# A change to a kernel

A Trainium2 kernel in raw Bass. Each change is traced through the code before it is run; then its result is given, and at the end why.

## The inputs

From the reference program:

~~~python
kernel_name = 'mk_decoder_postln_d1_seqx_r8_75a005'
~~~

The reference program's inputs, by name, type and shape:

~~~text
x: float32 [32, 64, 256]
ctx_2048: float32 [32, 64, 256]
L0_attn_Wq: float32 [256, 2048]
L0_attn_bq: float32 [2048]
L0_attn_Wc: float32 [256, 1]
L0_attn_bc: float32 [1]
L0_attn_Wk: float32 [256, 128]
L0_attn_bk: float32 [128]
L0_attn_Wv: float32 [256, 128]
L0_attn_bv: float32 [128]
L0_attn_Wlk: float32 [256, 2048]
L0_attn_blk: float32 [2048]
L0_attn_Wlv: float32 [256, 2048]
L0_attn_blv: float32 [2048]
L0_attn_qn_w: float32 [128]
L0_attn_kn_w: float32 [128]
L0_attn_sink_k: float32 [16, 128]
L0_attn_sink_v: float32 [16, 128]
L0_attn_Wo: float32 [2048, 256]
L0_attn_bo: float32 [256]
L0_xattn_Wh: float32 [2, 128, 128]
L0_xattn_wg_w: float32 [256, 256]
L0_xattn_wo_w: float32 [256, 256]
L0_xattn_gn_gamma: float32 [256]
L0_xattn_gn_beta: float32 [256]
L0_ffn_Wr: float32 [8, 256]
L0_ffn_Wg: float32 [8, 176, 256]
L0_ffn_Wu: float32 [8, 176, 256]
L0_ffn_Wd: float32 [8, 256, 176]
L0_ffn_Wsg: float32 [352, 256]
L0_ffn_Wsu: float32 [352, 256]
L0_ffn_Wsd: float32 [256, 352]
~~~

## The kernel

This version passes the check below. Parts that the changes do not touch are left out, as marked.

~~~python
from contextlib import ExitStack
import numpy as np
import concourse.bass as bass
from concourse import mybir
F32 = mybir.dt.float32
F32R = mybir.dt.float32r
BF16 = mybir.dt.bfloat16
U32 = mybir.dt.uint32
I32 = mybir.dt.int32
ALU = mybir.AluOpType
ACT = mybir.ActivationFunctionType
AX_X = mybir.AxisListType.X
P = 128
B, S, D = 32, 64, 256
TOK = B * S
TILES = TOK // P
KD = D // P
NH, HD = 16, 128
G = 4
ST = NH // G
STEPS = TILES * ST
GW = G * HD
BLK = 16
NC = S // BLK
NE_ = B * NC
# ... lines 26 to 31 left out
RH = D // HD
NE, EF, SF = 8, 176, 352
# ... lines 34 to 37 left out
CHUNKS = TILES // CH
CT = CH * P
PARTS = 3
# ... lines 41 to 47 stand in the diff
CW_BANKS = (4, 5, 6, 7, 0, 2, 1, 4)
EH = EF // 2
# ... lines 50 to 55 left out
XD = D + 2
# ... lines 57 to 64 left out
def wait(eng, sem, value):
    if not (isinstance(value, int) and value <= 0):
        eng.wait_ge(sem, value)
def carry(nc, stats):
    nc.vector.tensor_copy(stats[:, 101:102], stats[:, 0:1])
def program(nc, a, out, scratch):
    with ExitStack() as ctx:
        def sb(name, shape, dt=F32):
# ... lines 73 to 85 stand in the diff
            "rot_c": sb("rot_c", [P, 2, HD]),
            "rot_s": sb("rot_s", [P, 2, ROT]),
            "ckT": sb("ckT", [P, NE_]),
            "sink_rows": sb("sink_rows", [P, D]),
            "stats": sb("stats", [P, 128]),
            "w_parts": sb("w_parts", [P, CT], BF16),
            "wds_raw": sb("wds_raw", [P, 2, D]),
# ... lines 93 to 100 stand in the diff
        mem["routed_rows"] = routed_rows
        mem["cleared"] = ctx.enter_context(nc.semaphore("cleared"))
        mem["bo_loaded"] = ctx.enter_context(nc.semaphore("bo_loaded"))
        mem["sinks_placed"] = ctx.enter_context(nc.semaphore("sinks_placed"))
        mem["scattered"] = [ctx.enter_context(nc.semaphore(f"scattered{f}")) for f in range(CHUNKS)]
# ... lines 106 to 119 stand in the diff
def prologue(nc, a, scratch, mem, banks):
    w_split, wo, ident = mem["w_split"], mem["wo"], mem["ident"]
# ... lines 122 to 125 left out
    spare = arena[:, 8192:KEPT0]
    cw = mem["x1_flat"]
    late = arena[:, KEPT0:ARENA]
# ... lines 129 to 142 left out
    norm_w = late[:, 2240:2496].rearrange("p (k d) -> p k d", k=2)
    sink_vT = late[:, 2496:2512]
    blvT = late[:, 2512:2528]
    bv_c = late[:, 2528:2529]
    bc_b = late[:, 2529:2530]
    logit = late[:, 2530:2546]
    weight = late[:, 2546:2562]
    one = [late[:, 2562 + i:2563 + i] for i in range(6)]
    mask = late[:, 2568:2568 + G * NK]
# ... lines 152 to 158 stand in the diff
            mem["used"].append(handle.num)
            return handle
# ... lines 161 to 170 left out
        cw_ready, cw_by_act, cw_by_dve = sem("cw_ready"), sem("cw_by_act"), sem("cw_by_dve")
# ... lines 172 to 180 left out
        def _(sp):
            sp.dma_start(x_blk, a["x"].rearrange("(e r) d -> e r d", r=BLK)).then_inc(loaded_blk, 16)
            sp.dma_start(x_t, a["xT"].rearrange("(k p) n -> p k n", p=P)[:, :, 0:P]).then_inc(x_loaded, 16)
            sp.dma_start(wo[:, :, :], a["Wo"].rearrange("(h p) n -> p h n", p=P)).then_inc(loaded_wo, 16)
# ... lines 185 to 192 left out
            for g in range(ST):
                for i, name in enumerate(("bq", "blk")):
                    sp.dma_start(mem["qk_bias"][:, i, g * GW:(g + 1) * GW],
                                 a[name][:, g * GW:(g + 1) * GW].partition_broadcast(P)).then_inc(mem["bias_loaded"][min(g, 1)], 16)
# ... lines 197 to 202 stand in the diff
            act.dma_start(bc_b, a["bc"].partition_broadcast(P)).then_inc(loaded_blk, 16)
            for dst, src in ((sink_vT, a["sink_vT"]), (blvT, a["blvT"])):
                act.dma_start(dst, src).then_inc(loaded_sink, 16)
            act.dma_start(ident[:, :], a["ident"]).then_inc(ident_loaded, 16)
            act.dma_start(whT, a["WhT"].rearrange("h e d -> e h d")).then_inc(whT_loaded, 16)
            def high(i, k):
                src, hi, _ = halves_of(i, k)
                nc.scalar.activation(hi, src, ACT.Copy).then_inc(split_hi, 1)
# ... lines 211 to 218 stand in the diff
                             (wv6, a["Wv"].rearrange("(k p) n -> p k n", p=P)),
                             (bk_b, a["bk"].partition_broadcast(P)), (bv_c, a["bvT"])):
                act.dma_start(dst, src).then_inc(loaded_entry_w, 16)
            for dst, src in ((cos_e, a["cos_entry"]), (sin_e, a["sin_entry"]),
# ... lines 223 to 225 left out
                act.dma_start(dst, src).then_inc(loaded_const, 16)
# ... lines 227 to 233 left out
            nc.scalar.activation(entryT, banks[0][:, 0:KD * P].rearrange("p (k e) -> p k e", k=KD),
                                 ACT.Copy).then_inc(entryT_copied, 1)
            act.wait_ge(cv_raw, 1)
            nc.scalar.activation(cvT, banks[2][:, 0:P], ACT.Identity, bias=bv_c).then_inc(cvT_done, 1)
            for i in (0, 2):
                act.wait_ge(cw_ready, i + 1)
                nc.scalar.activation(cw[:, 2 * i * D:2 * (i + 1) * D], banks[CW_BANKS[i]][:, :], ACT.Copy,
                                     scale=0.5).then_inc(cw_by_act, 1)
# ... lines 242 to 244 left out
            for i in (4, 6, 7):
                act.wait_ge(cw_ready, i + 1)
                nc.scalar.activation(cw[:, 2 * i * D:2 * (i + 1) * D], banks[CW_BANKS[i]][:, :], ACT.Copy,
                                     scale=0.5).then_inc(cw_by_act, 1)
        @block.gpsimd
        def _(pool):
# ... lines 251 to 257 left out
            pool.dma_start(mem["sink_rows"][SINK0 + NH:SINK0 + SINKS, :], a["bo"]).then_inc(bo_loaded, 16)
# ... lines 259 to 261 left out
            nc.gpsimd.tensor_scalar(sink_l[:, SINK0:SINK0 + (lw + 1) * (NH - 1) + 1:lw + 1], sink_vT, 0.5, None,
                                    ALU.mult).then_inc(pool_own, 1)
            pool.wait_ge(pool_own, 5)
            nc.gpsimd.tensor_scalar(sink_l[:, lw - 1::lw], blvT, 0.5, None, ALU.mult).then_inc(sink_l_ready, 1)
# ... lines 266 to 270 left out
            nc.gpsimd.tensor_scalar(one[1], one[0], 1.0 / HD, RMS_EPS, ALU.mult, ALU.add).then_inc(pool_own, 1)
# ... lines 272 to 274 left out
        def _(dve):
# ... lines 276 to 286 left out
            nc.vector.tensor_scalar(logit, logit, one[3], None, ALU.subtract).then_inc(w_logits, 1)
# ... lines 288 to 292 left out
            for r in range(BLK):
                nc.vector.tensor_scalar(diag[:, r, :], ident[:, :], weight[:, r:r + 1], None, ALU.mult).then_inc(diag_ready, 1)
            def low(i, k):
                src, hi, lo = halves_of(i, k)
# ... lines 297 to 302 left out
            nc.vector.tensor_copy(mem["identb"][:, :], ident[:, :]).then_inc(identb_ready, 1)
# ... lines 304 to 336 left out
            nc.vector.tensor_tensor(rows, banks[3][SINK0:SINK0 + SINKS, 0:D], rows, ALU.add).then_inc(sink_rows_done, 1)
            for i in (1, 3, 5):
                dve.wait_ge(cw_ready, i + 1)
                nc.vector.tensor_scalar(cw[:, 2 * i * D:2 * (i + 1) * D], banks[CW_BANKS[i]][:, :], 0.5, None,
                                        ALU.mult).then_inc(cw_by_dve, 1)
# ... lines 342 to 347 left out
        def _(pe):
# ... lines 349 to 375 left out
            for i in range(NH // 2):
                if CW_BANKS[i] == 1:
                    pe.wait_ge(ck_sumsq, 1)
                if i == CW_AGAIN:
                    pe.wait_ge(cw_by_act, 1)
                nc.tensor.matmul(banks[CW_BANKS[i]][:, :], cvT, wo[:, 2 * i:2 * i + 2, :], start=True, stop=True).then_inc(cw_ready, 1)
            pe.wait_ge(sink_rows_done, 1)
            pe.wait_ge(ck_ready, 1)
            nc.tensor.transpose(banks[3][:, D:D + P], ck_rot, ident[:, :]).then_inc(ck_turned, 1)
            pe.wait_ge(cw_by_act, 2)
# ... lines 386 to 392 left out
def store_cw(eng, scratch, mem, half):
    to = scratch.rearrange("(b h c) n -> c b h n", h=NH, c=NC)
    cw = mem["x1_flat"].rearrange("p (h n) -> p h n", h=NH)
    cols = slice(half * NH // 2, (half + 1) * NH // 2)
    for c in range(NC):
        eng.dma_start(to[c, :, cols, :], cw[c::NC, cols, :]).then_inc(mem["cw_stored"], 16)
def attention(nc, a, scratch, mem, banks):
    cursor = [0]
    def carve(n):
        cursor[0] += n
        return mem["arena"][:, cursor[0] - n:cursor[0]]
    qk_b = carve(2 * GW)
    squares = carve(2 * GW)
    rot = [carve(2 * GW), carve(2 * GW)]
# ... lines 407 to 413 stand in the diff
    p_comp = carve(PC + NH)
    pcT = carve(P)
    cw_t = carve(D)
    x_t = carve(D).rearrange("p (k n) -> p k n", k=KD)
    x_res = carve(D)
    h_sb = carve(D)
    assert cursor[0] <= KEPT0
    cursor[0] = KEPT0
# ... lines 422 to 428 stand in the diff
    ss, inv = stats[:, 8:16], stats[:, 16:24]
    mx, sums, rsums = stats[:, 24:32], stats[:, 32:40], stats[:, 40:48]
    bn, mv, rstd, var_eps = stats[:, 48:54], stats[:, 54:56], stats[:, 56:57], stats[:, 57:58]
    ms = stats[:, 64:72]
    rms_eps, ln_eps = stats[:, 104:112], stats[:, 112:113]
    bank_q, bank_k, bank_v, bank_t0, bank_t1, bank_s, bank_p, bank_o = banks
    with ExitStack() as ctx:
        def sem(name):
            handle = ctx.enter_context(nc.semaphore(name))
            mem["used"].append(handle.num)
            return handle
# ... lines 440 to 443 left out
        q_turned, k_turned, qT_copied, kT_copied = sem("q_turned"), sem("k_turned"), sem("qT_copied"), sem("kT_copied")
        ck_placed, scored, maxed, s_shifted = sem("ck_placed"), sem("scored"), sem("maxed"), sem("s_shifted")
        exped, e_summed, e_recip, probs = sem("exped"), sem("e_summed"), sem("e_recip"), sem("probs")
        p_turned, pT_copied, ctx_ready, ctx_copied = sem("p_turned"), sem("pT_copied"), sem("ctx_ready"), sem("ctx_copied")
        x_loaded, res_loaded, cw_loaded = sem("x_loaded"), sem("res_loaded"), sem("cw_loaded")
        x_high, x_split = sem("x_high"), sem("x_split")
        pc_turned, pcT_copied, o_ready = sem("pc_turned"), sem("pcT_copied"), sem("o_ready")
# ... lines 451 to 456 stand in the diff
            return not isinstance(s0, int) or 0 <= s0 + g - lag < STEPS
        def tiles(eng, tile):
            tile(0, 0)
            tile(1, ST)
            with eng.Fori(2, TILES) as t:
                tile(t, t * ST)
            tile(TILES, STEPS)
        @block.sync
        def _(sp):
            xT = a["xT"].rearrange("(k p) (t n) -> t p k n", p=P, n=P)
            xr = a["x"].rearrange("(t p) d -> t p d", p=P)
            cwr = scratch.rearrange("(t r) n -> t r n", r=P)
            def at(view, t):
                return view[t] if isinstance(t, int) else view[bass.ds(t, 1)][0]
# ... lines 471 to 473 left out
            def rest(t):
                wait(sp, h_summed, t)
# ... lines 476 to 486 stand in the diff
            clear(0)
# ... lines 488 to 502 stand in the diff
                wait(pe, free, s)
                n = 0
                for k in range(KD):
                    for xs, part in ((x_hi, 0), (x_lo, 0), (x_hi, 1)):
                        last = nc.tensor.matmul(bank[:, :], xs[:, k, :], w_split[:, i, part, k, g * GW:(g + 1) * GW],
# ... lines 508 to 510 left out
            def tile(t, s0):
                for g in range(ST):
                    s = s0 + g
                    if isinstance(t, int) and t == 0 and g == 2:
# ... lines 515 to 537 stand in the diff
                            nc.tensor.matmul(bank_o[:, 0:D], pcT, cw_t, start=False, stop=False)
                            nc.tensor.matmul(bank_o[:, 0:D], sinkT[SINK0:SINK0 + SINKS, :],
                                             mem["sink_rows"][SINK0:SINK0 + SINKS, :], start=False,
                                             stop=True).then_inc(o_ready, 1)
                    if has(s0, g, 3):
# ... lines 543 to 549 left out
                        if g == 2:
                            nc.tensor.transpose(bank_p[0:PC + NH, 256:256 + P], p_comp, ident[:, :]).then_inc(pc_turned, 1)
                    if has(s0, g, 2):
                        wait(pe, s_shifted, s - 2)
                        wait(pe, kT_copied, s - 1)
                        wait(pe, qT_copied, s - 1)
# ... lines 556 to 567 left out
                    if has(s0, g, 3):
                        wait(pe, pT_copied, s - 2)
                        wait(pe, v_copied, s - 2)
                        wait(pe, qT_copied, min(s - 1, STEPS) if isinstance(s, int) else s - 1)
# ... lines 572 to 582 left out
        def _(act):
            def tile(t, s0):
# ... lines 585 to 597 stand in the diff
                            wait(act, pc_turned, t)
                        wait(act, ctx_ready, s - 3)
                        if isinstance(t, int) and t == 0 and g == 3:
                            act.wait_ge(zeroed, 5)
                        src = bank_p[:, 0:256].rearrange("p (a q) -> p a q", a=2)
# ... lines 603 to 607 left out
                        if g == 2:
                            wait(act, o_ready, t - 1)
                            for b in range(2):
                                nc.scalar.activation(pcT[b * PC:(b + 1) * PC, b * S:(b + 1) * S],
                                                     bank_p[0:PC, 256 + b * S:256 + (b + 1) * S], ACT.Copy)
                            nc.scalar.activation(sinkT[SINK0:SINK0 + NH, :], bank_p[PC:PC + NH, 256:256 + P],
                                                 ACT.Copy).then_inc(pcT_copied, 1)
                    if has(s0, g, 2):
                        wait(act, s_shifted, s - 1)
# ... lines 617 to 623 stand in the diff
                        for h in range(2 * G):
                            if h == G:
                                wait(act, k_biased, s + 1)
                            last = nc.scalar.activation(squares[:, h * HD:(h + 1) * HD], qk_b[:, h * HD:(h + 1) * HD], ACT.Square,
                                                        accum_out=ss[:, h:h + 1])
# ... lines 629 to 634 stand in the diff
            nc.vector.memset(pT, 0.0).then_inc(zeroed, 1)
            nc.vector.memset(pcT, 0.0).then_inc(zeroed, 1)
            nc.vector.memset(sinkT[SINK0:P, :], 1.0).then_inc(zeroed, 1)
            def split(t):
# ... lines 639 to 642 left out
                nc.vector.tensor_tensor(x_lo, x_t, x_hi.bitcast(F32), ALU.subtract).then_inc(x_split, 1)
            def tile(t, s0):
                for g in range(ST):
                    s = s0 + g
                    if g == 0 and has(s0, 0, 0) and not (isinstance(t, int) and t == 0):
                        split(t)
                    if has(s0, g, 1):
# ... lines 650 to 652 left out
                        rr = heads(r, 2 * G)[:, :, 0:ROT]
                        nc.vector.tensor_tensor(rr, rr, heads(rot_part, 2 * G), ALU.add).then_inc(rotated, 1)
# ... lines 655 to 660 stand in the diff
                        wait(dve, h_stats, t)
                        carry(nc, stats)
                        nc.vector.bn_aggr(mv, bn).then_inc(h_mv, 1)
                    if has(s0, g, 2):
# ... lines 665 to 671 left out
                        nc.vector.tensor_tensor(shifted[:, :, S:NK], sc[:, :, S:NK], over(mx[:, G:2 * G], NC + 1),
                                                ALU.subtract).then_inc(s_shifted, 1)
# ... lines 674 to 681 left out
                    if has(s0, g, 2):
# ... lines 683 to 690 left out
                        nc.vector.tensor_tensor(heads(p_loc, G), e_sb[:, :, 0:S], over(rsums[:, 0:G], S), ALU.mult)
                        if gg == 0:
                            wait(dve, pc_turned, t)
                        nc.vector.tensor_tensor(p_comp[:, gg * G * NC:(gg + 1) * G * NC].rearrange("p (h c) -> p h c", h=G),
# ... lines 695 to 700 stand in the diff
                                                ALU.add).then_inc(k_biased, 1)
                        wait(dve, k_turned, s - 1)
                        wait(dve, q_biased, s + 1)
                        wait(dve, k_biased, s + 1)
                        nc.vector.tensor_tensor(
# ... lines 706 to 715 stand in the diff
        def _(pool):
            pool.dma_start(ctx_sink := p_comp[:, 0:NH], a["sink_kT"]).then_inc(sinks_placed, 16)
# ... lines 718 to 721 left out
            def tile(t, s0):
                for g in range(ST):
                    s = s0 + g
                    if has(s0, g, 1):
# ... lines 726 to 729 left out
                        src = qk_b.rearrange("p (i h d) -> p i h d", i=2, h=G)
# ... lines 731 to 746 left out
                        nc.gpsimd.tensor_tensor(r, r, over(inv, HD), ALU.mult).then_inc(normed, 1)
                    if g == ST - 1 and has(s0, 0, ST):
                        rsqrt_var(t - 1)
                    if has(s0, g, 1):
                        gg = (g + ST - 1) % ST
                        tt = t if g else t - 1
                        src = (ckT_at(tt)).rearrange("p (b c) -> p b c", b=2)
# ... lines 754 to 758 left out
            def rsqrt_var(t):
                wait(pool, h_mv, t + 1)
                nc.gpsimd.tensor_tensor(var_eps, mv[:, 1:2], ln_eps, ALU.add).then_inc(var_ready, 1)
                wait(pool, var_ready, t + 1)
                nc.gpsimd.tensor_tensor(rstd, var_eps, neg_half[:, 0:1], ALU.pow).then_inc(rstd_ready, 1)
            tiles(pool, tile)
def mixing(nc, a, mem, psum):
    arena, x1, ident = mem["arena"], mem["x1"], mem["ident"]
# ... lines 767 to 771 left out
    def carve(n):
        cursor[0] += n
        assert cursor[0] <= ARENA - 2 * TILES * D
        return low[:, cursor[0] - n:cursor[0]]
    gT = [carve(D) for _ in range(2)]
    cT = [carve(RING * D).rearrange("p (h n) -> p h n", h=RH) for _ in range(2)]
    gram, wh = mem["gram"], mem["wh"]
# ... lines 779 to 783 left out
    wd_raw = mem["wo"][0:EH, :, :]
    wds_raw = [mem["wds_raw"][:, 0, :], mem["wds_raw"][:, 1, :], mem["sink_rows"][:, :]]
    gu, wd, wds, _ = ffn_weights(mem)
    wo_w, gamma, beta, wr, before = ffn_small(mem)
    b_xg = [psum[:, i * 512:(i + 1) * 512] for i in range(2)]
    b_v = [psum[:, (2 + i) * 512:(2 + i) * 512 + D] for i in range(2)]
    b_s = psum[:, 6 * 512:7 * 512]
    with ExitStack() as ctx:
# ... lines 792 to 797 stand in the diff
        s_closed, decayed, mix_ready = sem("s_closed"), sem("decayed"), sem("mix_ready")
        raw_loaded, ffn_hi, ffn_lo, wd_loaded = mem["raw_loaded"], sem("ffn_hi"), sem("ffn_lo"), sem("wd_loaded")
        wd_hi_ready, wds_high, small_loaded = sem("wd_hi_ready"), sem("wds_high"), sem("small_loaded")
        block = ctx.enter_context(nc.Block())
        quarter = {t0 + q: (kind, q) for kind, t0 in (("gate", 0), ("down", 5), ("up", 10)) for q in range(4)}
        def buffer(t):
            return first_ctx(mem) if t == 0 else cT[t // RING % 2][:, :, t % RING * P:(t % RING + 1) * P]
        def quarter_of(kind, part, q):
# ... lines 806 to 808 left out
            v = raw if part is None else gu[:, int(kind == "up"), part]
            return v[:, q // 2, q % 2 * FALL // 2:(q % 2 + 1) * FALL // 2]
        @block.sync
        def _(sp):
            cTv = a["ctxT"].rearrange("(h p) n -> p h n", p=P)
            def load(t0, n):
                sp.dma_start(cT[t0 // RING % 2][:, :, t0 % RING * P:(t0 % RING + n) * P],
# ... lines 816 to 823 stand in the diff
            for i in range(SFT):
                sp.dma_start(wds_raw[i][0:srows(i), :], a["down"][NE * EF + i * P:NE * EF + i * P + srows(i), :]).then_inc(wds_loaded, 16)
            sp.wait_ge(v_ready, RING)
            load(2 * RING, RING)
# ... lines 828 to 830 left out
            sp.wait_ge(v_ready, 2 * RING)
            load(3 * RING, RING)
            sp.dma_start(decay[0:S, :], a["decay"]).then_inc(decay_loaded, 16)
            for dst, src in ((wo_w, a["wo_w"].rearrange("(k p) n -> p k n", p=P)), *[(gb[:, k:k + 1], a[name][:, k * P:(k + 1) * P].rearrange("o p -> p o"))
                               for gb, name in ((gamma, "gn_gamma"), (beta, "gn_beta")) for k in range(KD)], (wr, a["WrT"].rearrange("(k p) e -> p k e", p=P)),
                             (before, a["before"].partition_broadcast(P))):
                sp.dma_start(dst, src).then_inc(small_loaded, 16)
# ... lines 838 to 850 stand in the diff
                        pe.wait_ge(mem["ctx_loaded"], 16)
                    else:
                        pe.wait_ge(cT_loaded[t // RING % 2], 16 * (t // (2 * RING) + 1))
                    for h in range(RH):
                        last = nc.tensor.matmul(b_xg[i][:, D + h * P:D + (h + 1) * P], gram[:, h, :], buffer(t)[:, h, :],
# ... lines 856 to 861 stand in the diff
                    last.then_inc(v_ready, 1)
                if t > 0:
                    wait(pe, xg_copied, t)
                    for b in range(2):
                        for h in range(RH):
                            c = h * P + b * S
                            last = nc.tensor.matmul(b_s[0:S, h * S:(h + 1) * S], gT[1 - i][:, c:c + S], x1T[:, t - 1, c:c + S],
# ... lines 869 to 874 stand in the diff
            for t in range(TILES):
                kind, q = quarter.get(t, (None, 0))
                if kind in ("gate", "up"):
                    act.wait_ge(raw_loaded, 16 * KD * (1 if kind == "gate" else 2))
                    nc.scalar.activation(quarter_of(kind, 0, q), quarter_of(kind, None, q), ACT.Copy).then_inc(ffn_hi, 1)
                wait(act, xg_ready, t + 1)
                nc.scalar.activation(x1T[:, t, :], b_xg[t % 2][:, 0:D], ACT.Copy)
                wait(act, s_added, t - 1)
                nc.scalar.activation(gT[t % 2], b_xg[t % 2][:, D:2 * D], ACT.Copy).then_inc(xg_copied, 1)
# ... lines 884 to 888 left out
        def _(dve):
            nc.vector.memset(mixT, 0.0).then_inc(zeroed, 1)
            nc.vector.memset(zero, 0.0).then_inc(zeroed, 1)
            for t in range(TILES):
                wait(dve, v_ready, t + 1)
                nc.vector.tensor_copy(v_all[:, t, :], b_v[t % 2]).then_inc(v_stored, 1)
                kind, q = quarter.get(t, (None, 0))
                if kind == "down":
                    dve.wait_ge(wd_loaded, 32)
                    nc.vector.tensor_copy(quarter_of(kind, 0, q), quarter_of(kind, None, q)).then_inc(wd_hi_ready, 1)
                elif kind is not None:
                    dve.wait_ge(ffn_hi, q + 1 + 4 * (kind == "up"))
                    nc.vector.tensor_tensor(quarter_of(kind, 1, q), quarter_of(kind, None, q),
                                            quarter_of(kind, 0, q).bitcast(F32), ALU.subtract).then_inc(ffn_lo, 1)
            dve.wait_ge(s_closed, 1)
            dve.wait_ge(decay_loaded, 16)
            nc.vector.tensor_tensor(mix[0:S, :], b_s[0:S, 0:RH * S], decay[0:S, :], ALU.mult).then_inc(decayed, 1)
# ... lines 906 to 910 left out
            dve.wait_ge(v_stored, TILES)
# ... lines 912 to 931 left out
RING = 4
# ... lines 933 to 946 left out
def feed_forward(nc, a, mem, psum, out, routed_rows, y_rows, f32r):
    arena, x1, ident, stats = mem["arena"], mem["x1"], mem["ident"], mem["stats"]
    x1_row = mem["x1_row"]
# ... lines 950 to 955 left out
    def carve(n):
        cursor[0] += n
        assert cursor[0] <= FFN_KEPT0
        return low[:, cursor[0] - n:cursor[0]]
# ... lines 960 to 969 left out
    wo_w, gamma, beta, wr, before = ffn_small(mem)
# ... lines 971 to 983 left out
    wg = mem["wg"]
# ... lines 985 to 1036 left out
    with ExitStack() as ctx:
        def sem(name):
            return ctx.enter_context(nc.semaphore(name))
        o_ready, o_stats, o_mv, o_neg, o_var, o_rstd, o_bias = [sem("o_" + n) for n in ("ready", "stats", "mv", "neg", "var", "rstd", "bias")]
        n_ready, n_turned, n_scaled, wy_ready, mixed = [sem(n) for n in ("n_ready", "n_turned", "n_scaled", "wy_ready", "mixed")]
        gate_ready, gate_stored = sem("gate_ready"), sem("gate_stored")
        h_ready, h_stats, h_mv, h_neg, h_var, h_rstd, h_bias = [sem("h_" + n) for n in ("ready", "stats", "mv", "neg", "var", "rstd", "bias")]
# ... lines 1044 to 1057 left out
        first_in, both_in, t_stats, t_mv, t_neg, t_var, t_rstd, t_bias, t_normed, stored = [
            sem("t_" + n) for n in ("first_in", "both_in", "stats", "mv", "neg", "var", "rstd", "bias", "normed", "stored")]
# ... lines 1060 to 1063 left out
        def has(b):
            return 0 <= b < NBLK
        @block.sync
        def _(sp):
            def load(b):
                wait(sp, ys_ready, b - XS + 1)
                r = sp.value_load(row_of[0:1, b:b + 1], min_val=0, max_val=ROWS - P)
                sp.dma_start(xs[b % XS], routed_rows[bass.ds(r, P), :]).then_inc(xs_loaded[b % XS], 16)
# ... lines 1072 to 1086 left out
            for q in range(CHUNKS):
# ... lines 1088 to 1090 left out
                sp.dma_start(o[:, q * CH:(q + 1) * CH, :], four(x1, q)).then_inc(stored, 16)
            sp.wait_ge(stored, 16 * CHUNKS)
        @block.tensor
        def _(pe):
# ... lines 1095 to 1136 left out
            def count(f):
# ... lines 1138 to 1146 left out
                src = seen if f else zero[:, 0:NE]
# ... lines 1148 to 1318 left out
        def _(act):
# ... lines 1320 to 1322 left out
            def norm(src, dst, buffers):
                _, _, rstd, _, bias = buffers
# ... lines 1325 to 1339 left out
            def norm_x2(f):
                act.wait_ge(h_bias, f + 1)
                norm(lambda t: y[f % 2][:, t * D:(t + 1) * D], lambda t: x1[:, f * CH + t, :], norm_h).then_inc(x2_ready, 1)
            def copy_x2T(f):
# ... lines 1344 to 1349 left out
                nc.scalar.activation(x2T[f], b_f[f % 2], ACT.Copy).then_inc(x2T_copied, 1)
# ... lines 1351 to 1353 left out
            def raise_x2(f):
                act.wait_ge(x2T_copied, f + 1)
                wait(act, u_ready, SFT * f)
                nc.scalar.activation(x2_hi, x2T[f].rearrange("p (k n) -> p k n", k=KD), ACT.Copy).then_inc(high, 1)
# ... lines 1358 to 1362 left out
            def hid_up(f, i):
# ... lines 1364 to 1366 left out
                nc.scalar.activation(hid_hi[j % 2][0:n, :], hid[j % 2][0:n, :], ACT.Copy).then_inc(hid_high, 1)
# ... lines 1368 to 1413 left out
            def xs_high(b):
                act.wait_ge(xs_turned, b + 1)
                wait(act, gu_done, b - 1)
                nc.scalar.activation(xh[b % 2], b_x[b % 2].rearrange("p (k n) -> p k n", k=KD), ACT.Copy).then_inc(xh_ready, 1)
# ... lines 1418 to 1421 left out
            def h_high(b):
                act.wait_ge(h_turned, b + 1)
                wait(act, y_done, b - 1)
                nc.scalar.activation(hh[b % 2], b_h[b % 2], ACT.Copy).then_inc(hh_ready, 1)
            def keep(b):
                act.wait_ge(y_done, b + 1)
                if b >= YS:
                    act.wait_ge(y_sent[b % YS], 16 * (b // YS))
                nc.scalar.activation(ys[b % YS], b_y[b % 2], ACT.Identity, scale=xs[b % XS][:, D + 1:D + 2]).then_inc(ys_ready, 1)
# ... lines 1431 to 1443 left out
            for q in range(CHUNKS):
                act.wait_ge(t_bias, q + 1)
                norm(lambda t: x1[:, q * CH + t, :], lambda t: x1[:, q * CH + t, :], norm_o if q % 2 else norm_h).then_inc(t_normed, 1)
        @block.vector
        def _(dve):
# ... lines 1449 to 1457 left out
            def moments(srcs, buffers, stats_sem, mv_sem, neg_sem, n):
                mv, _, _, neg, _ = buffers
# ... lines 1460 to 1468 left out
                nc.vector.tensor_scalar(neg.unsqueeze(2), mv[:, :, 0:1], -1.0, None, ALU.mult).then_inc(neg_sem, 1)
# ... lines 1470 to 1474 left out
            def gate_n(f):
                dve.wait_ge(n_scaled, f + 1)
                dve.wait_ge(gate_stored, f + 1)
                nc.vector.tensor_tensor(turned[f % 2], turned[f % 2], gateT[:, f * CH * D:(f + 1) * CH * D], ALU.mult).then_inc(wy_ready, 1)
            def moments_h(f):
                dve.wait_ge(mixed, f + 1)
                dve.wait_ge(n_turned, f + 1)
                nc.vector.tensor_tensor(tok(y[f % 2]), tok(b_f[f % 2]), four(x1, f), ALU.add).then_inc(h_ready, 1)
# ... lines 1483 to 1661 left out
        def _(pool):
# ... lines 1663 to 1668 left out
            def rsqrt(buffers, eps, neg_sem, var_sem, rstd_sem, bias_sem, n):
                mv, ve, rstd, neg, bias = buffers
# ... lines 1671 to 1767 left out
    before = (np.arange(NE)[None] < np.arange(NE)[:, None]).astype(np.float32).reshape(1, -1)
# ... lines 1769 to 1771 left out
def kernel(**inputs):
# ... lines 1773 to 1802 left out
    scratch = nc.dram_tensor("cw_scratch", (NE_ * NH, D), F32, kind="Internal").ap()
# ... lines 1804 to 1806 left out
~~~

## The check

Each version is built for the chip and then run in the instruction-level simulator with its race detector on. The run must end, and the outputs must be finite and agree with the reference within bounds. A version can fail by a data race, a semaphore race, a deadlock, NaN or inf, wrong values, a read of memory that it has not written, or a refusal by the build. The simulator fills memory that was never written with NaN and refuses most reads of bytes that still belong to an earlier tile. The race detector takes semaphore waits and drains, with what follows from them, as order. Queue order serves between TensorE's matmuls and transposes, except in the row-tile case below; on another engine it does not order a compute instruction's write after an earlier compute instruction's read, whatever the distance. It also counts as data races, when nothing orders them, two engines on one PSUM bank and 32-partition quadrant, reads included; two matmuls from different row tiles of one tiling mode into one bank and quadrant; and two Pool instructions in which different Q7 cores both read or both write the same 16 partitions, the cores being counted from each operand's start partition. A wait on an engine's compute instruction covers its earlier compute instructions. Most reads of SBUF or PSUM bytes last written under another tensor's name are refused, padding included.

## Change 1, to the kernel above

~~~diff
--- before.py
+++ after.py
@@ -41,7 +41,7 @@
 RMS_EPS = 1e-6
 LN_EPS = 1e-5
 GN_EPS = 1e-3
-KEPT0 = 9728
+KEPT0 = 9600
 ARENA = KEPT0 + 2848
 SCALE = float(HD) ** -0.5
 CW_AGAIN = NH // 2 - 1
@@ -73,13 +73,9 @@
             return ctx.enter_context(nc.sbuf_tensor(name, shape, dt))
         mem = {
             "w_split": sb("w_split", [P, 3, 2, KD, NH * HD], F32R),
-            "wo": sb("wo", [P, NH, D]),
-            "x1_row": sb("x1", [P, TILES, XD]),
             "arena": sb("arena", [P, ARENA]),
             "x_parts": sb("x_parts", [P, 2, KD, P], F32R),
             "gram": sb("gram", [P, RH, HD]),
-            "wh": sb("wh", [P, RH, HD]),
-            "wg": sb("wg", [P, KD, D]),
             "ident": sb("ident", [P, P]),
             "identb": sb("identb", [P, P], BF16),
             "maskb": sb("maskb", [P, G * NK], BF16),
@@ -93,8 +89,7 @@
         }
         routed_rows = nc.dram_tensor("routed_rows", (ROWS, XD), F32, kind="Internal").ap()
         y_rows = nc.dram_tensor("y_rows", (2 * TOK + ROWS, D), F32, kind="Internal").ap()
-        mem["x1"] = mem["x1_row"][:, :, 0:D]
-        mem["x1_flat"] = mem["x1_row"][:, :, :].rearrange("p t d -> p (t d)")[:, 0:TILES * D]
+        mem["x1_rows"] = nc.dram_tensor("x1_rows", (TILES, P, D), F32, kind="Internal").ap()
         psum = ctx.enter_context(nc.psum_tensor("psum", [P, 8 * 512], F32))
         banks = [psum[:, i * 512:(i + 1) * 512] for i in range(8)]
         mem["used"] = []
@@ -106,14 +101,23 @@
         mem["first_sent"] = [[ctx.enter_context(nc.semaphore(f"first_sent{i}{t}")) for t in range(CH)] for i in range(2)]
         mem["y_sent"] = [ctx.enter_context(nc.semaphore(f"y_sent{i}")) for i in range(YS)]
         mem["cw_stored"] = ctx.enter_context(nc.semaphore("cw_stored"))
-        mem["wg_loaded"] = ctx.enter_context(nc.semaphore("wg_loaded"))
+        mem["x1_stored"] = ctx.enter_context(nc.semaphore("x1_stored"))
         mem["ctx_loaded"] = ctx.enter_context(nc.semaphore("ctx_loaded"))
         mem["raw_loaded"] = ctx.enter_context(nc.semaphore("raw_loaded"))
         mem["bias_loaded"] = [ctx.enter_context(nc.semaphore(f"bias_loaded{i}")) for i in range(2)]
         with nc.sbuf_tensor("qk_bias", [P, 2, NH * HD], F32) as qk_bias:
             mem["qk_bias"] = qk_bias
-            prologue(nc, a, scratch, mem, banks)
-            attention(nc, a, scratch, mem, banks)
+            with nc.sbuf_tensor("wo_raw", [P, NH, D], F32, side="right") as wo, \
+                    nc.sbuf_tensor("x_block", [P, TILES * D], F32, side="right") as x_block:
+                mem["wo"], mem["x1_flat"] = wo, x_block[:, :]
+                prologue(nc, a, scratch, mem, banks)
+            with nc.sbuf_tensor("wo_parts", [P, 2, NH, D], F32R, side="right") as wo_parts, \
+                    nc.sbuf_tensor("ctx_parts", [P, 2, GW], F32R, side="right") as ctx_parts:
+                mem["wo_parts"], mem["ctx_parts"] = wo_parts, ctx_parts
+                attention(nc, a, scratch, mem, banks)
+            for name, shape in (("wo", [P, NH, D]), ("x1_row", [P, TILES, XD]), ("wh", [P, RH, HD]), ("wg", [P, KD, D])):
+                mem[name] = ctx.enter_context(nc.sbuf_tensor(name, shape, F32, side="right"))
+            mem["x1"] = mem["x1_row"][:, :, 0:D]
             mixing(nc, a, mem, psum)
         with nc.sbuf_tensor("ffn_parts", [P, 2 * NH * HD], F32R) as ffn_parts:
             feed_forward(nc, a, mem, psum, out, routed_rows, y_rows, ffn_parts)
@@ -152,7 +156,7 @@
     lw = SINK0 + SINKS
     sink_l = spare[:, 0:NH * lw]
     x_t = first_ctx(mem)
-    whT = mem["wg"][:, 0, :].rearrange("p (h d) -> p h d", h=RH)
+    whT = late[:, 0:256].rearrange("p (h d) -> p h d", h=RH)
     with ExitStack() as ctx:
         def sem(name):
             handle = ctx.enter_context(nc.semaphore(name))
@@ -197,6 +201,9 @@
             sp.wait_ge(cw_by_act, NH // 8)
             sp.wait_ge(cw_by_dve, NH // 8)
             store_cw(sp, scratch, mem, 0)
+            sp.wait_ge(cw_by_act, 5)
+            sp.wait_ge(cw_by_dve, 3)
+            store_cw(sp, scratch, mem, 1)
         @block.scalar
         def _(act):
             act.dma_start(wc_b, a["Wc"].partition_broadcast(P)).then_inc(loaded_blk, 16)
@@ -211,8 +218,6 @@
             act.wait_ge(gram_ready, 1)
             nc.scalar.activation(mem["gram"][:, :, :], banks[2][:, 0:RH * HD].rearrange("p (h e) -> p h e", h=RH),
                                  ACT.Copy).then_inc(gram_copied, 1)
-            act.dma_start(mem["wh"][:, :, :], a["Wh"].rearrange("h d e -> d h e")).then_inc(mem["wg_loaded"], 16)
-            act.dma_start(mem["wg"][:, :, :], a["wg_w"].rearrange("(k p) n -> p k n", p=P)).then_inc(mem["wg_loaded"], 16)
             act.wait_ge(w_logits, 1)
             nc.scalar.activation(weight, logit, ACT.Exp).then_inc(w_exp, 1)
             for dst, src in ((wk6, a["Wk"].rearrange("(k p) n -> p k n", p=P)),
@@ -407,7 +412,6 @@
     rot_part = carve(2 * G * ROT)
     qT = carve(GW)
     v_sb = [carve(GW) for _ in range(ST)]
-    ctxT = carve(GW)
     shifted = heads(carve(G * NK), G)
     e_sb = heads(carve(G * NK), G)
     p_loc = carve(G * S)
@@ -422,7 +426,9 @@
     pT = carve(GW).rearrange("p (h q) -> p h q", h=G)
     kT = [carve(G * 2 * NK).rearrange("p (h b k) -> p h b k", h=G, b=2) for _ in range(ST)]
     sinkT = carve(P)
-    w_split, wo, x1, ident = mem["w_split"], mem["wo"], mem["x1"], mem["ident"]
+    w_split, ident = mem["w_split"], mem["ident"]
+    wo, wo_hi, wo_lo = mem["wo"], mem["wo_parts"][:, 0], mem["wo_parts"][:, 1]
+    ctx_hi, ctx_lo = mem["ctx_parts"][:, 0], mem["ctx_parts"][:, 1]
     x_hi, x_lo = mem["x_parts"][:, 0], mem["x_parts"][:, 1]
     stats = mem["stats"]
     neg_half = stats[:, 0:8]
@@ -451,6 +457,7 @@
         h_summed, h_stats, h_mv, rstd_ready, x1_ready = sem("h_summed"), sem("h_stats"), sem("h_mv"), sem("rstd_ready"), sem("x1_ready")
         var_ready = sem("var_ready")
         zeroed, sinks_placed = sem("zeroed"), mem["sinks_placed"]
+        wo_high, wo_split, ctx_split, x1_stored = sem("wo_high"), sem("wo_split"), sem("ctx_split"), mem["x1_stored"]
         bias_loaded = mem["bias_loaded"]
         block = ctx.enter_context(nc.Block())
         def has(s0, g, lag):
@@ -476,11 +483,14 @@
                 sp.dma_start(x_res, at(xr, t)).then_inc(res_loaded, 16)
                 wait(sp, o_ready, t)
                 sp.dma_start(cw_t, at(cwr, t)).then_inc(cw_loaded, 16)
+            def keep(t):
+                wait(sp, x1_ready, t)
+                dst = mem["x1_rows"][t - 1] if isinstance(t, int) else mem["x1_rows"][bass.ds(t - 1, 1)][0]
+                sp.dma_start(dst, h_sb).then_inc(x1_stored, 16)
             rows_of = mem["routed_rows"].rearrange("(t p r) d -> t p r d", p=P, r=8)
             nothing = mem["wds_raw"][:, :, :].rearrange("p i d -> p (i d)")[:, 0:XD].unsqueeze(1).to_broadcast([P, 8, XD])
             def clear(t):
                 sp.dma_start(at(rows_of, t), nothing).then_inc(mem["cleared"], 16)
-            store_cw(sp, scratch, mem, 1)
             tokens(1)
             sp.wait_ge(mem["cw_stored"], 16 * 2 * NC)
             rest(0)
@@ -488,15 +498,18 @@
             with sp.Fori(1, TILES - 1) as t:
                 tokens(t + 1)
                 rest(t)
+                keep(t)
                 clear(t)
             for t in range(TILES - 1, ROWS // (8 * P)):
                 clear(t)
             rest(TILES - 1)
+            keep(TILES - 1)
             sp.dma_start(first_ctx(mem), a["ctxT"].rearrange("(h p) n -> p h n", p=P)[:, :, 0:P]).then_inc(mem["ctx_loaded"], 16)
             sp.wait_ge(q_biased, STEPS)
             sp.wait_ge(k_biased, STEPS)
             for k in range(KD):
                 load_raw(sp, a, mem, "gateT", k)
+            keep(TILES)
         @block.tensor
         def _(pe):
             def project(s, g, i, bank, free, done):
@@ -515,23 +528,26 @@
                         keep_running(nc, mem, bank_o, 45)
                     if has(s0, g, 2):
                         wait(pe, normed, s - 1)
-                        wait(pe, ctx_copied, s - 3)
                         wait(pe, kT_copied, s - 2)
                         src = rot[g % 2]
-                        for j in range(G):
-                            last = nc.tensor.transpose(bank_t0[:, j * P:(j + 1) * P], src[:, j * HD:(j + 1) * HD], ident[:, :])
-                        last.then_inc(q_turned, 1)
                         for j in range(G):
                             last = nc.tensor.transpose(bank_t1[:, j * P:(j + 1) * P],
                                                        src[:, GW + j * HD:GW + (j + 1) * HD], ident[:, :])
                         last.then_inc(k_turned, 1)
+                        wait(pe, ctx_split, s - 3)
+                        for j in range(G):
+                            last = nc.tensor.transpose(bank_t0[:, j * P:(j + 1) * P], src[:, j * HD:(j + 1) * HD], ident[:, :])
+                        last.then_inc(q_turned, 1)
                     if has(s0, g, 4):
-                        wait(pe, ctx_copied, s - 3)
+                        wait(pe, ctx_split, s - 3)
+                        if isinstance(t, int) and t == 1:
+                            pe.wait_ge(wo_split, g + 1)
                         if g == 0:
                             wait(pe, h_summed, t - 1)
                         for j in range(G):
-                            nc.tensor.matmul(bank_o[:, 0:D], ctxT[:, j * P:(j + 1) * P], wo[:, g * G + j, :],
-                                             start=g == 0 and j == 0, stop=False)
+                            for m, (c, w) in enumerate(((ctx_hi, wo_hi), (ctx_hi, wo_lo), (ctx_lo, wo_hi))):
+                                nc.tensor.matmul(bank_o[:, 0:D], c[:, j * P:(j + 1) * P], w[:, g * G + j, :],
+                                                 start=g == 0 and j == 0 and m == 0, stop=False)
                         if g == ST - 1:
                             wait(pe, pcT_copied, t)
                             wait(pe, cw_loaded, t * 16)
@@ -585,13 +601,13 @@
                 for g in range(ST):
                     s = s0 + g
                     if has(s0, g, 2):
-                        wait(act, q_turned, s - 1)
+                        wait(act, k_turned, s - 1)
                         wait(act, scored, s - 2)
-                        nc.scalar.activation(qT, bank_t0[:, :], ACT.Copy).then_inc(qT_copied, 1)
-                        wait(act, k_turned, s - 1)
                         nc.scalar.activation(kT[(g + 2) % ST][:, :, :, 0:S],
                                              bank_t1[:, :].rearrange("p (h b k) -> p h b k", h=G, b=2),
                                              ACT.Copy).then_inc(kT_copied, 1)
+                        wait(act, q_turned, s - 1)
+                        nc.scalar.activation(qT, bank_t0[:, :], ACT.Copy).then_inc(qT_copied, 1)
                     if has(s0, g, 3):
                         wait(act, p_turned, s - 2)
                         if g == 2:
@@ -617,7 +633,7 @@
                         nc.scalar.activation(e_sb, shifted, ACT.Exp, scale=SCALE).then_inc(exped, 1)
                     if has(s0, g, 3):
                         wait(act, ctx_ready, s - 2)
-                        nc.scalar.activation(ctxT, bank_t0[:, :], ACT.Copy, scale=0.5).then_inc(ctx_copied, 1)
+                        nc.scalar.activation(ctx_hi, bank_t0[:, :], ACT.Copy, scale=0.5).then_inc(ctx_copied, 1)
                     if has(s0, g, 0):
                         wait(act, q_biased, s + 1)
                         wait(act, ms_ready, s)
@@ -629,6 +645,11 @@
                         last.then_inc(summed_sq, 1)
                         wait(act, v_proj, s + 1)
                         nc.scalar.activation(v_sb[g], bank_v[:, :], ACT.Copy).then_inc(v_copied, 1)
+                        if isinstance(t, int) and t == 0:
+                            if g == 0:
+                                act.wait_ge(mem["cw_stored"], 16 * 2 * NC)
+                            nc.scalar.activation(wo_hi[:, g * G:(g + 1) * G, :], wo[:, g * G:(g + 1) * G, :],
+                                                 ACT.Copy).then_inc(wo_high, 1)
             tiles(act, tile)
         @block.vector
         def _(dve):
@@ -655,6 +676,7 @@
                     if g == ST - 1 and has(s0, 0, ST):
                         wait(dve, o_ready, t)
                         wait(dve, res_loaded, t * 16)
+                        wait(dve, x1_stored, (t - 1) * 16)
                         nc.vector.tensor_tensor(h_sb, bank_o[:, 0:D], x_res, ALU.add).then_inc(h_summed, 1)
                         wait(dve, h_summed, t)
                         nc.vector.bn_stats(bn, h_sb).then_inc(h_stats, 1)
@@ -695,6 +717,10 @@
                                                 e_sb[:, :, S:S + NC], over(rsums[:, G:2 * G], NC), ALU.mult)
                         nc.vector.tensor_tensor(p_comp[:, PC + gg * G:PC + (gg + 1) * G].unsqueeze(2), e_sb[:, :, NK - 1:NK],
                                                 rsums[:, G:2 * G].unsqueeze(2), ALU.mult).then_inc(probs, 1)
+                    if has(s0, g, 3):
+                        wait(dve, ctx_copied, s - 2)
+                        nc.vector.scalar_tensor_tensor(out=ctx_lo, in0=bank_t0[:, :], scalar=0.5, in1=ctx_hi.bitcast(F32),
+                                                       op0=ALU.mult, op1=ALU.subtract).then_inc(ctx_split, 1)
                     if has(s0, g, 0):
                         wait(dve, k_proj, s + 1)
                         nc.vector.tensor_tensor(qk_b[:, GW:2 * GW], bank_k[:, :], mem["qk_bias"][:, 1, g * GW:(g + 1) * GW],
@@ -706,10 +732,13 @@
                             rot[g % 2].rearrange("p (i h d) -> p i h d", i=2, h=G),
                             qk_b.rearrange("p (i h d) -> p i h d", i=2, h=G),
                             mem["rot_c"][:, :, :].unsqueeze(2).to_broadcast([P, 2, G, HD]), ALU.mult).then_inc(cos_part, 1)
+                        if isinstance(t, int) and t == 0:
+                            dve.wait_ge(wo_high, g + 1)
+                            nc.vector.tensor_tensor(wo_lo[:, g * G:(g + 1) * G, :], wo[:, g * G:(g + 1) * G, :],
+                                                    wo_hi[:, g * G:(g + 1) * G, :].bitcast(F32), ALU.subtract).then_inc(wo_split, 1)
                     if g == ST - 1 and has(s0, 0, ST):
                         wait(dve, rstd_ready, t)
-                        dst = x1[:, t - 1, :] if isinstance(t, int) else x1[:, bass.ds(t - 1, 1), :].squeeze(1)
-                        nc.vector.tensor_scalar(dst, h_sb, mv[:, 0:1], rstd, ALU.subtract, ALU.mult).then_inc(x1_ready, 1)
+                        nc.vector.tensor_scalar(h_sb, h_sb, mv[:, 0:1], rstd, ALU.subtract, ALU.mult).then_inc(x1_ready, 1)
             tiles(dve, tile)
             wait(dve, x1_ready, TILES)
         @block.gpsimd
@@ -792,6 +821,8 @@
         def sem(name):
             return ctx.enter_context(nc.semaphore(name))
         cT_loaded = [sem(f"cT_loaded{i}") for i in range(2)]
+        x1_loaded = [sem(f"x1_loaded{q}") for q in range(TILES // RING)]
+        wh_loaded, wg_loaded = sem("wh_loaded"), sem("wg_loaded")
         xg_ready, v_ready, xg_copied, v_stored = sem("xg_ready"), sem("v_ready"), sem("xg_copied"), sem("v_stored")
         s_added = sem("s_added")
         decay_loaded, zeroed, wds_loaded = sem("decay_loaded"), sem("mix_zeroed"), sem("wds_loaded")
@@ -816,8 +847,16 @@
                              cTv[:, :, t0 * P:(t0 + n) * P]).then_inc(cT_loaded[t0 // RING % 2], 16)
             def down(f0, f1):
                 sp.dma_start(wd_raw[:, f0:f1, :], a["down"][f0 * EH:f1 * EH, :].rearrange("(f p) n -> p f n", p=EH)).then_inc(wd_loaded, 16)
+            sp.dma_start(wh[:, :, :], a["Wh"].rearrange("h d e -> d h e")).then_inc(wh_loaded, 16)
             load(1, RING - 1)
-            load(RING, RING)
+            for q in range(TILES // RING):
+                if q == TILES // RING - 1:
+                    sp.wait_ge(mem["x1_stored"], 16 * TILES)
+                sp.dma_start(x1[:, q * RING:(q + 1) * RING, :],
+                             mem["x1_rows"][q * RING:(q + 1) * RING].rearrange("t p d -> p t d")).then_inc(x1_loaded[q], 16)
+                if q == 0:
+                    load(RING, RING)
+            sp.dma_start(mem["wg"][:, :, :], a["wg_w"].rearrange("(k p) n -> p k n", p=P)).then_inc(wg_loaded, 16)
             down(0, NE)
             down(NE, 2 * NE)
             sp.wait_ge(mem["cleared"], 16 * (ROWS // (8 * P)))
@@ -838,13 +877,14 @@
             sp.wait_ge(small_loaded, 16 * 7)
         @block.tensor
         def _(pe):
-            pe.wait_ge(mem["wg_loaded"], 32)
             pe.wait_ge(zeroed, 2)
             nc.tensor.matmul(b_s[0:S, 0:RH * S], zero[:, 0:S], zero[:, 0:RH * S], start=True, stop=False)
             for t in range(TILES + 1):
                 i = t % 2
                 if t < TILES:
                     wait(pe, xg_copied, t - 1)
+                    if t % RING == 0:
+                        pe.wait_ge(x1_loaded[t // RING], 16)
                     for k in range(KD):
                         nc.tensor.transpose(b_xg[i][:, k * P:(k + 1) * P], x1[:, t, k * P:(k + 1) * P], ident[:, :])
                     if t == 0:
@@ -856,6 +896,8 @@
                                                 start=True, stop=True)
                     last.then_inc(xg_ready, 1)
                     wait(pe, v_stored, t - 1)
+                    if t == 0:
+                        pe.wait_ge(wh_loaded, 16)
                     for h in range(RH):
                         last = nc.tensor.matmul(b_v[i][:, h * HD:(h + 1) * HD], buffer(t)[:, h, :], wh[:, h, :],
                                                 start=True, stop=True)
@@ -869,6 +911,7 @@
                                                     start=False, stop=False)
                     last.then_inc(s_added, 1)
             nc.tensor.matmul(b_s[0:S, 0:RH * S], zero[:, 0:S], zero[:, 0:RH * S], start=False, stop=True).then_inc(s_closed, 1)
+            pe.wait_ge(wg_loaded, 16)
             keep_running(nc, mem, psum[:, 4 * 512:5 * 512], 60)
         @block.scalar
         def _(act):
~~~

### Trace

1. Hunks in order.
 - KEPT0 goes from 9728 to 9600, so ARENA is 12448.
 - `wo`, `x1_row`, `wh` and `wg` leave the left-side dict. `x1_rows` in DRAM and semaphore `x1_stored` are added, and `wg_loaded` leaves `mem`.
 - Right-side scopes: `wo_raw` + `x_block` (prologue), `wo_parts` + `ctx_parts` (attention), then `wo`, `x1_row`, `wh`, `wg`.
 - `whT` moves to `late[:, 0:256]`. SP stores cw half 1 in the prologue. ACT drops the wh and wg loads.
 - Attention: `ctxT` is dropped, F32R halves and `wo_high`, `wo_split`, `ctx_split` are added.
 - SP gains `keep`. PE turns k before q, and projects with three matmuls per head.
 - ACT copies kT before qT, and writes `ctx_hi` and `wo_hi`. DVE writes `ctx_lo` and `wo_lo`, normalises `h_sb` in place and waits on `x1_stored`.
 - Mixing: loads of `wh`, `x1` and `wg` on SP, with PE waits.

2. Space in bytes. Left side: 98304 + 49792 + 2048 + 1024 + 512 + 256 + 552 + rot_c 1024 + rot_s 512 (ROT 64, see step 9) + 512 + 1024 + 512 + 1024 + 2048 = 159144. With `qk_bias` 16384 it is 175528. Prologue: + 32768 = 208296. Attention: + 32768 + 4096 = 212392. Mixing: + 16384 + 16512 + 1024 + 2048 = 211496. The usable space is about 208 KiB. Attention fits with about 400 bytes left, and rounding 552 up to 576 leaves it fitting.

3. Is `wo` read after its bytes were given away? `wo_raw` takes the top 16384 bytes and `x_block` the next, if the right side stacks downwards. `wo_parts[:, 1]` then lies exactly on `wo_raw`, and `wo_parts[:, 0]` on `x_block`. `wo_lo` slice g is written where `wo` slice g is read, element for element, after `dve.wait_ge(wo_high, g + 1)`. Later slices still hold bytes written under `wo_raw`. `wo_hi` covers cw, guarded by `act.wait_ge(mem["cw_stored"], 16 * 2 * NC)` = 128, that is eight DMAs. The name rule is kept.

4. Stores of cw: half 1 waits for `cw_by_act` 5 (i = 0, 2, 4, 6, 7) and `cw_by_dve` 3 (i = 1, 3, 5). Both counts are reached. `whT` against the other `late` tiles below 2240 rests on lines left out. `sink_l` needs 16 * lw columns; with SINK0 = 64, lw = 81 and 1296 fits 1408.

5. Transposes swapped. Does `wait(dve, k_turned, s - 1)` still protect the q half of `rot[g % 2]`? It now completes before the q transposes. From s = 3, DVE has already passed `wait(dve, ctx_copied, s - 2)`. That follows `ctx_ready`, which PE issues after the q transposes of the same step. At s = 2, DVE has consumed that step's scores, and PE's scoring also follows the q transposes; the wait itself is left out, though ACT's `exped` also follows its wait on `q_turned`. PE's overwrite of bank_t0 after qT has the `qT_copied, s - 1` wait in the scoring part. Closed.

6. bank_t0 readers: ACT copies `ctx_hi`, then DVE waits `ctx_copied, s - 2`, and PE's next q transpose waits for `ctx_split`. ACT rewrites `ctx_hi` after `ctx_ready, s - 2`, later in PE order than the lag-4 projection. Last trip: s = STEPS + 3 waits for `ctx_split` STEPS, which is the total. The DVE operand pair is one PSUM tensor and one SBUF tensor, which is legal.

7. Deadlock? At t = 0, DVE waits for `wo_high, g + 1` after `k_biased` and `cos_part`. ACT reaches it after `k_biased, s + 1` and `v_proj, s + 1`, neither of which needs the later DVE work. At t = 1 PE waits for `wo_split` 1 to 4, all made at t = 0. The `keep` chain: DVE tile 2 waits for `x1_stored` 16; keep(1) needs `x1_ready` 1 from tile 1. Tile 16 needs 240; keep(15) needs `x1_ready` 15. No cycle.

8. `h_sb` in place: `bn_stats` read it earlier on DVE, and `rstd_ready` follows `h_mv` from the later `bn_aggr`, so the write is ordered. One store is in flight at a time. DRAM rows 0 to 14 are known stored to SP through `x1_ready` 16, since DVE waited for 240 before it. Row 15 has `sp.wait_ge(mem["x1_stored"], 16 * TILES)`.

9. What about the source of keep(16)? It is `h_sb` in the arena, and the DMA is SP's last act in attention with no wait behind it. Its place: 4096 + 8·ROT + 512 + 2048 + 552 + 256 + 80 + 128 + 1024 is the end of `h_sb`. With ROT = 64 that is 9208, so `h_sb` is columns 8952 to 9208. (The old total, 9720, fits 9728.)

10. Who writes those columns in mixing? `low` is limited to ARENA − 8192 = 4256 columns, and the two 4096-column arrays, evidently `x1T` and `v_all`, take the rest. If `low` is first, the second array spans 8352 to 12448, and `h_sb` lies on its tiles 2 and 3. If the arrays are first, `low` starts at 8192: `gT` takes 512 columns, and `h_sb` falls mostly in `cT[0]`, part of which `load(1, RING - 1)` writes at once. With `low` in the middle, tile 2 of the last array is hit again. The base lines are left out, but each plausible layout meets these columns early.

11. Does something order tile 2 after keep(16)? `x1T[:, 2]` or `v_all[:, 2]` needs `x1_loaded[0]`, `xg_ready` and `v_ready`. The q = 0 load is issued with no wait on `x1_stored`; the 256 wait stands only before q = 3, so it reaches PE at tile 8. The Trainium skill's DMA page calls two DMAs through the same engine not ordered, and gives the completion semaphore as the ordering a kernel author has. A block end that waited for DMAs would close this. Yet DMAs begun in attention (`ctx_loaded`, `cleared`, `raw_loaded`) are waited for inside mixing, and two of the blocks end with explicit DMA waits, so it seems not to.

12. The remaining mixing waits: `wh_loaded` 16 before the first v matmul, and `wg_loaded` 16 at PE's end. `x1` reads of tile t have `x1_loaded[t // RING]`. These close.

13. The arithmetic, counts and space hold. The forecast fault is the final `h_sb` store still reading the arena while mixing overwrites it, a write after read. It would be reported as a data race. Doubt remains over the hidden arena bases and what ends a block.

Verdict before the run: it fails with a data race (chance of passing: 36 in 100).

### Result

The version passed the check. It also gave the right result on a Trainium2 chip.

## Why change 1 passed

A near version read memory that it had not written, or went out of bounds:

~~~text
RuntimeError: Attempt to read data for sbuf tensor wo_parts (id: 23) accessed memory that's potentially conflicting with
  - wo_raw (line 110, 
~~~

From that version to this one:

~~~diff
--- before.py
+++ after.py
@@ -428,5 +428,5 @@
     sinkT = carve(P)
     w_split, ident = mem["w_split"], mem["ident"]
-    wo_hi, wo_lo = mem["wo_parts"][:, 0], mem["wo_parts"][:, 1]
+    wo, wo_hi, wo_lo = mem["wo"], mem["wo_parts"][:, 0], mem["wo_parts"][:, 1]
     ctx_hi, ctx_lo = mem["ctx_parts"][:, 0], mem["ctx_parts"][:, 1]
     x_hi, x_lo = mem["x_parts"][:, 0], mem["x_parts"][:, 1]
@@ -649,5 +649,5 @@
                             if g == 0:
                                 act.wait_ge(mem["cw_stored"], 16 * 2 * NC)
-                            nc.scalar.activation(wo_hi[:, g * G:(g + 1) * G, :], wo_lo[:, g * G:(g + 1) * G, :].bitcast(F32),
+                            nc.scalar.activation(wo_hi[:, g * G:(g + 1) * G, :], wo[:, g * G:(g + 1) * G, :],
                                                  ACT.Copy).then_inc(wo_high, 1)
             tiles(act, tile)
@@ -735,5 +735,5 @@
                         if isinstance(t, int) and t == 0:
                             dve.wait_ge(wo_high, g + 1)
-                            nc.vector.tensor_tensor(wo_lo[:, g * G:(g + 1) * G, :], wo_lo[:, g * G:(g + 1) * G, :].bitcast(F32),
+                            nc.vector.tensor_tensor(wo_lo[:, g * G:(g + 1) * G, :], wo[:, g * G:(g + 1) * G, :],
                                                     wo_hi[:, g * G:(g + 1) * G, :].bitcast(F32), ALU.subtract).then_inc(wo_split, 1)
                     if g == ST - 1 and has(s0, 0, ST):
~~~

The riskiest place is `Wo`, which the prologue loads under `wo_raw` and attention reads after that scope has closed, while `wo_parts` owns the same bytes. Three lines keep it right. `wo, wo_hi, wo_lo = mem["wo"], ...` keeps the old tensor, and both first readers take `wo[:, g * G:(g + 1) * G, :]`.

The near version read those bytes as `wo_lo[...].bitcast(F32)`, which is `wo_parts`. Its message names a read for `wo_parts` that conflicts with `wo_raw`. The reader is likely the ScalarE copy into `wo_hi`, because DVE waits for `wo_high` first. The rule comes from the stated check and the message: most reads of bytes last written under another tensor's name are refused.

The message also supports the overlay of `wo_parts` on `wo_raw`. With it, `wo_lo` slice g replaces only `wo` slice g, after `dve.wait_ge(wo_high, g + 1)`. PE waits for `wo_split`. `wo_hi` lies over the old cw block, and `act.wait_ge(mem["cw_stored"], 16 * 2 * NC)`, 128 for eight stores, holds its write back.

The trace in hindsight. The forecast went wrong on `keep(TILES)`. Step 10 turned guessed arena bases into "each plausible layout meets these columns early". Step 11 added a guess about what ends a block: "it seems not to". Neither was checked, and the race forecast rested on both.

The printed lines show a store of `h_sb` and a 256 wait before the last `x1` load. They show no mixing write proven to fall on columns 8952 to 9208, so they did not carry a race verdict. The run reports none.

Step 3 was right: it found the overlay and the name rule, and the near run agrees. It should have been named as the riskiest access. Recounted, step 2's 212392 bytes with about 400 left, step 4's counts and step 8's 240 and 256 hold. The suspected store stands in the passing version and is no fault under the check; the chip result was right too.

To carry over. When a change reuses a closed tensor's bytes for a new one, check that each first read of the old data still goes through the old tensor, and that each overwrite waits for that read. Do not forecast a race from an overlap whose base no printed line gives.
